# A change to a kernel

A Trainium2 kernel in raw Bass for eight cores. Each change is traced through the code before it is run; then its result is given, and at the end why.

## The inputs

From the reference program:

~~~python
kernel_name = 'mk_metaformer_d1_conv_nhwc384_1a5eb8'
_drawn_inputs = setup_inputs
def setup_inputs(seed: int = 0):
    np.random.seed(seed)
    _w = jnp.asarray
    def _rec_inputs():
        import jax
        import jax.numpy as jnp
        _gk = jax.random.key(seed)
        x = -0.0005963 + 1.001 * jax.random.normal(jax.random.fold_in(_gk, 1), (8, 32, 32, 384), jnp.float32)
        return x
    x = _rec_inputs()
    def _L0_conv_setup():
        import jax, jax.numpy as jnp
        import numpy as np
        B, H, W, DIM = (8, 32, 32, 384)
        HEAD_DIM = 32
        NUM_HEADS = DIM // HEAD_DIM
        ATTN_DIM = NUM_HEADS * HEAD_DIM
        GP_NUM = 20
        key = jax.random.key(seed)
        k1, k2, k3, k4 = jax.random.split(key, 4)
        x = jax.random.normal(k1, (B, H, W, DIM), dtype=jnp.float32)
        W_qkv = jax.random.normal(k2, (DIM, 3 * ATTN_DIM), dtype=jnp.float32) * DIM ** (-0.5)
        gp_w = jax.random.normal(k3, (GP_NUM, DIM), dtype=jnp.float32) * DIM ** (-0.5)
        t_param = jnp.ones((1,), dtype=jnp.float32)
        W_proj = jax.random.normal(k4, (ATTN_DIM, DIM), dtype=jnp.float32) * ATTN_DIM ** (-0.5)
        return {'x': x, 'W_qkv': W_qkv, 'gp_w': gp_w, 't_param': t_param, 'W_proj': W_proj}
    _L0_conv_all = _L0_conv_setup()
    _L0_conv_in = {k: v for k, v in _L0_conv_all.items() if k in ('W_qkv', 'gp_w', 't_param', 'W_proj', )}
    del _L0_conv_all
    def _L0_ffn_setup():
        import jax, jax.numpy as jnp
        import numpy as np
        D_MODEL = 384
        D_FF = 1536
        key = jax.random.key(seed)
        k_x, k1, k2, k3, k4 = jax.random.split(key, 5)
        std = 0.02
        return {'x': jax.random.normal(k_x, (16, 2048, D_MODEL), dtype=jnp.float32), 'c_fc_1': std * jax.random.normal(k1, (1536, 32), dtype=jnp.float32), 'c_fc_2': std * jax.random.normal(k2, (1, 12), dtype=jnp.float32), 'c_proj_1': std * jax.random.normal(k3, (32, 1536), dtype=jnp.float32), 'c_proj_2': std * jax.random.normal(k4, (12, 1), dtype=jnp.float32)}
    _L0_ffn_all = _L0_ffn_setup()
    _L0_ffn_in = {k: v for k, v in _L0_ffn_all.items() if k in ('c_fc_1', 'c_fc_2', 'c_proj_1', 'c_proj_2', )}
    del _L0_ffn_all
    return {
        "x": x,
        "L0_conv_W_qkv": _L0_conv_in["W_qkv"],
        "L0_conv_gp_w": _L0_conv_in["gp_w"],
        "L0_conv_t_param": _L0_conv_in["t_param"],
        "L0_conv_W_proj": _L0_conv_in["W_proj"],
        "L0_ffn_c_fc_1": _L0_ffn_in["c_fc_1"],
        "L0_ffn_c_fc_2": _L0_ffn_in["c_fc_2"],
        "L0_ffn_c_proj_1": _L0_ffn_in["c_proj_1"],
        "L0_ffn_c_proj_2": _L0_ffn_in["c_proj_2"],
    }
def setup_inputs(seed=0):
    import zlib
    import numpy as np
    out = dict(_drawn_inputs(seed))
    spreads = {}
    factors = {'L0_conv_gp_w': 8.0,
     'L0_ffn_c_fc_1': 8.0,
     'L0_ffn_c_fc_2': 8.0,
     'L0_ffn_c_proj_1': 8.0,
     'L0_ffn_c_proj_2': 8.0}
    for name, (base, spread) in spreads.items():
        noise = np.random.default_rng([zlib.crc32(name.encode()), seed]).standard_normal(out[name].shape)
        drawn = base * np.exp(spread * noise) if base else spread * noise
        out[name] = jnp.asarray(drawn.astype(out[name].dtype))
    for name, factor in factors.items():
        out[name] = (out[name] * factor).astype(out[name].dtype)
    return out
~~~

## The kernel

This version passes the check below. Parts that the changes do not touch are left out, as marked.

~~~python
from contextlib import ExitStack
import concourse.bass as bass
from concourse import mybir
F32 = mybir.dt.float32
F32R = mybir.dt.float32r
ALU = mybir.AluOpType
ACT = mybir.ActivationFunctionType
X = mybir.AxisListType.X
P = 128
CORES = 8
TOK, DIM = 1024, 384
HEAD_DIM, GP_NUM, FF = 32, 20, 1536
HEADS = DIM // HEAD_DIM
HG = P // HEAD_DIM
GROUPS = HEADS // HG
KC = DIM // P
TT = TOK // P
CH = 512
NC = TOK // CH
KRON = 32
KIN = DIM // KRON
FB = FF // P
NT = HG * TT
SCALE = float(HEAD_DIM) ** -0.5
SPLIT = 3 * HEAD_DIM
AUG = SPLIT + 2
TILES = HEADS * TT
LAG = 13
AV_LAG = 2
AV_RUN = 2
RING, COPIES, VALUES, G_SLOTS = 6, 3, 4, 2
AV_PARTS = P // HEAD_DIM
AV_W = TOK // AV_PARTS
PIECES = 4
PIECE = TOK // PIECES
S_BANK, ST_BANK, GG_BANK, AV_BANK, SIDE_BANK = 0, 2, 4, 6, 7
CHUNK = 2
CHUNKS = TT // CHUNK
CW = CHUNK * P
TILE_BANKS = (0, 2)
Z_BANK, H_BANKS, P_BANK = 4, (1, 5, 6, 7), 3
PAIRS, HIDDEN = FB // 2, 12
WIDE = DIM + KRON
BY_HAND = 2
DRAIN = TILES - LAG
FILL = LAG - 1
assert FILL % 3 == 0
LOGIT_BANKS = (SIDE_BANK, AV_BANK)
WARM = (12, 4, 6)
QK0 = (("q", 0), ("k", 0), ("k", 1), ("q", 1))
def qk0_count(what, half):
    return QK0.index((what, half)) + 1
def qk0_bank(what, half):
    return 6 * half + (what == "k")
def xt_bank(t):
    return t if t < 6 else t - 4
def over(first, steps, pieces=6):
    return tuple(first + i * steps // pieces for i in range(pieces))
def every_other(first, steps, pieces=6):
    return tuple(first + 2 * (i * steps // pieces) for i in range(pieces))
def scores_first(s):
    return LAG < s <= TILES and s % 2 == 0
SIDE = [
    ("v", 0, 0, over(0, 2)), ("g", 0, 0, (2,)), ("g", 0, 1, (4,)), ("v", 0, 1, over(2, 4)),
    ("q", 1, 0, over(5, 4)), ("lse", 0, 0, (9,)), ("q", 1, 1, over(9, 4)), ("logit", 1, 0, (14,)), ("logit", 1, 1, (16,)),
    ("lse", 1, 0, (17,)), ("k", 1, 0, every_other(18, 2)), ("k", 1, 1, every_other(22, 2)), ("lse", 2, 0, (25,)),
    ("v", 1, 0, every_other(26, 3)), ("g", 1, 0, (32,)), ("lse", 3, 0, (33,)), ("g", 1, 1, (34,)),
    ("v", 1, 1, every_other(36, 3)), ("lse", 4, 0, (41,)), ("q", 2, 0, every_other(42, 2)),
    ("q", 2, 1, every_other(46, 2)), ("lse", 5, 0, (49,)), ("k", 2, 0, every_other(50, 2)),
    ("k", 2, 1, every_other(54, 2)), ("lse", 6, 0, (57,)), ("logit", 2, 0, (58,)), ("logit", 2, 1, (60,)),
    ("v", 2, 0, every_other(62, 2)), ("lse", 7, 0, (65,)), ("g", 2, 0, (66,)), ("g", 2, 1, (68,)),
    ("v", 2, 1, every_other(70, 2)), ("lse", 8, 0, (73,)),
    ("proj", 0, 0, (74, 74)), ("proj", 0, 1, (76, 76)), ("proj", 0, 2, (78, 78)), ("proj", 0, 3, (80, 80)), ("lse", 9, 0, (81,)),
    ("proj", 1, 4, (82, 82, 84, 84)), ("proj", 1, 5, (86, 86, 88, 88)), ("lse", 10, 0, (89,)),
    ("proj", 1, 6, (90, 90, 92, 92)), ("proj", 1, 7, (94, 94, 96, 96)), ("lse", 11, 0, (97,)),
    ("proj", 2, 0, (100, 100)), ("proj", 2, 1, (104, 104)),
]
W_PART_STEPS, FC1_AT = 7, 9
X_PART_AT, X_PART_STEPS = 18, 7
GW_EXP, GW_SUM, GW_NORM = (1, 18, 62), (2, 19, 63), (3, 20, 64)
FILL_TURNS = 6
SPLIT_FROM = {("q", 2): 48, ("k", 2): 52}
TAKE_Z, TAKE_MLP = (4, 9, 15), (8, 14, 20)
FOLDED = TT - CHUNK
PROJECT_AT, BACK_AT = (3, 5, 8), (11, 17, 23)
TURN_AT = {5: (2, 3), 10: (4,), 11: (5,), 16: (6,), 17: (7,)}
OUT_AT = {9: (0, 1, 2), 15: (3, 4, 5), 21: (6, 7, 8)}
STEPS = TILES + LAG + AV_LAG + 2
def s_bank(s):
    return (S_BANK, GG_BANK, ST_BANK)[s % 3] if s < FILL else S_BANK
def s_at(step):
    return [s for s in range(TILES) if (max(s - 2, 0) if s <= FILL else s - 1) == step]
def st_bank(j):
    return ST_BANK if j <= DRAIN else (ST_BANK, GG_BANK, S_BANK)[(j - 1 - DRAIN) % 3]
def gg_bank(j):
    return GG_BANK if j <= DRAIN else (GG_BANK, S_BANK, ST_BANK)[(j - DRAIN) % 3]
def side_turn(what, g, part):
    return [item[:3] for item in SIDE].index((what, g, part))
def shares():
    return [(g, t) for what, g, t, _ in SIDE if what == "proj"]
def share_of(g):
    return ((0,), (0, 1), (1,))[g]
def side_bank(turn):
    return AV_BANK if turn < FILL_TURNS and turn % 2 else SIDE_BANK
def turns_before(turn):
    return sum(side_bank(n) == side_bank(turn) for n in range(turn))
def side_done(what, g, part):
    return SIDE[side_turn(what, g, part)][3][-1] + 1
def split_step(what, g, piece):
    if g == 0:
        return side_done(what, g, piece // 2)
    return max(side_done(what, g, piece // 2) + 1 + piece % 2, SPLIT_FROM.get((what, g), 0) + piece)
def splits_at(step):
    return [(what, g, piece) for what in "qkg" for g in range(GROUPS) for piece in range(PIECES)
            if (g > 0 or what == "g") and split_step(what, g, piece) == step]
def metaformer_layer(nc, x, w_qkv, w_proj, w_proj_last, gp_blocks, t_param, fc1, fc2, p1, p2_blocks, p2, out):
    x_t = x.rearrange("(t p) c -> t p c", p=P)
    out_t = out.rearrange("(t p) c -> t p c", p=P)
    with ExitStack() as ctx:
        def sb(name, shape, dt=F32):
            return ctx.enter_context(nc.sbuf_tensor(name, shape, dt))
        def sem(name):
            return ctx.enter_context(nc.semaphore(name))
        wqkv = sb("wqkv", [P, GROUPS, 3, KC, P])
        wproj = sb("wproj", [P, KC, WIDE])
        gpb = sb("gpb", [P, GROUPS, HG * GP_NUM])
        fc1_s = sb("fc1_s", [P, FF], F32R)
        w_last = sb("w_last", [P, WIDE])
        f2_s = sb("f2_s", [P, KIN])
        p1_s = sb("p1_s", [P, FB, KRON])
        p2_s, p2_row = sb("p2_s", [P, DIM]), sb("p2_row", [P, KIN])
        f2_sum, f2_mean = sb("f2_sum", [P, 1]), sb("f2_mean", [P, 1])
        w_sum, w_mean = sb("w_sum", [P, KC]), sb("w_mean", [P, KC])
        ident = sb("ident", [P, P])
        fold, fold_half = sb("fold", [P, KRON]), sb("fold_half", [P, 2, KRON])
        tpar = sb("tpar", [P, 8])
        minus_half, minus_one = sb("minus_half", [P, 1]), sb("minus_one", [P, 1])
        eps1, eps2 = sb("eps1", [P, 1]), sb("eps2", [P, 1])
        y = sb("y", [P, TT, WIDE])
        xn_t = sb("xn_t", [P, KC, TOK])
        attn_t = sb("attn_t", [P, GROUPS, TOK])
        x_stats_s = sb("x_stats_s", [P, TT, 8])
        x_var, x_rstd = sb("x_var", [P, TT]), sb("x_rstd", [P, TT])
        y_stats_s = sb("y_stats_s", [P, TT, 8])
        ones = sb("ones", [P, (AUG - SPLIT) * HG * TOK // P])
        y_var, y_rstd = sb("y_var", [P, TT]), sb("y_rstd", [P, TT])
        z_s = sb("z_s", [P, CHUNKS, CW], F32R)
        mean_part = sb("mean_part", [P, TT])
        q_src, kg_src = sb("q_src", [P, TOK]), sb("kg_src", [P, TOK])
        q_hi, q_lo = sb("q_hi", [P, TOK], F32R), sb("q_lo", [P, TOK], F32R)
        k_hi, k_lo = sb("k_hi", [P, TOK], F32R), sb("k_lo", [P, TOK], F32R)
        g_hi, g_lo = sb("g_hi", [P, TOK], F32R), sb("g_lo", [P, TOK], F32R)
        q_st = sb("q_st", [AUG, HG, TOK], F32R)
        k_st = sb("k_st", [AUG, HG, TOK], F32R)
        ga_st = sb("ga_st", [SPLIT, G_SLOTS, TOK], F32R)
        gb_st = sb("gb_st", [SPLIT, G_SLOTS, TOK], F32R)
        gw = sb("gw", [P, NT, HEAD_DIM])
        gmax, gsum, grec = sb("gmax", [P, NT]), sb("gsum", [P, NT]), sb("grec", [P, NT])
        v_s = sb("v_s", [P, 2, TOK])
        neg_s = sb("neg_s", [P, COPIES, TOK])
        neg_max, row_sum = sb("neg_max", [P, TILES]), sb("row_sum", [P, TILES])
        log_sum, neg_lse = sb("log_sum", [P, TILES]), sb("neg_lse", [P, TILES])
        lse_hi, lse_lo = sb("lse_hi", [TT, P], F32R), sb("lse_lo", [TT, P], F32R)
        attn = sb("attn", [P, RING, TOK])
        csum, crec = sb("csum", [P, TILES]), sb("crec", [P, TILES])
        vc = sb("vc", [P, VALUES, HEAD_DIM])
        o_s = sb("o_s", [P, 2, AV_W])
        attn_flat = attn[:, :, :].rearrange("p r n -> p (r n)")
        xn = attn_flat[:, 0:TT * DIM].rearrange("p (t c) -> p t c", c=DIM)
        fc1_raw = attn_flat[:, TT * DIM:TT * DIM + FF]
        hidden_s = attn_flat[:, 0:HIDDEN * CH].rearrange("p (f n) -> p f n", n=CH)
        w_work = attn_flat[:, 0:3 * TOK]
        w_blocks = w_work[:, 0:KC * DIM].rearrange("p (k j i) -> p k j i", k=KC, i=KIN)
        w_rows = w_work[:, 0:KC * DIM].rearrange("p (a i) -> p a i", i=KIN)
        w_halves = w_work[:, KC * DIM:KC * DIM + 6 * KC * KRON].rearrange("p (a i) -> p a i", i=6)
        w_thirds = w_work[:, KC * DIM + 6 * KC * KRON:KC * DIM + 9 * KC * KRON].rearrange("p (a i) -> p a i", i=3)
        w_pair = w_work[:, KC * DIM + 9 * KC * KRON:KC * DIM + 10 * KC * KRON]
        z4 = g_hi[:, :].rearrange("p (t r j) -> p t r j", r=P // KRON, j=KRON)
        x_work = wqkv[:, 0, :, :, :].rearrange("p w k n -> p (w k n)")
        x_blocks = x_work[:, 0:DIM].rearrange("p (j i) -> p j i", i=KIN)
        x_halves = x_work[:, DIM:DIM + 6 * KRON].rearrange("p (j i) -> p j i", i=6)
        x_thirds = x_work[:, DIM + 6 * KRON:DIM + 9 * KRON].rearrange("p (j i) -> p j i", i=3)
        x_pair = x_work[:, DIM + 9 * KRON:DIM + 10 * KRON]
        part_s = q_src[:, 0:2 * WIDE].rearrange("p (i c) -> p i c", c=WIDE)
        mlp_part = o_s
        spread = kg_src[:, 0:2 * DIM].rearrange("p (i j k) -> p i j k", i=2, k=KIN)
        ps = ctx.enter_context(nc.psum_tensor("ps", [P, 8, CH], F32))
        def wide(bank):
            return ps[:, bank:bank + NC, :].rearrange("p a n -> p (a n)")
        x_loaded = [sem(f"x_loaded{i}") for i in range(TT)]
        qk0_in, qkv_in, v_in, fc1_in = sem("qk0_in"), sem("qkv_in"), sem("v_in"), sem("fc1_in")
        gp_in, weights_in, t_in = sem("gp_in"), sem("weights_in"), sem("t_in")
        last_attn = [sem(f"last_attn{c}") for c in range(AV_PARTS)]
        last_in, centred_ok, x_part_ok, x_part_step = (
            sem("last_in"), sem("centred_ok"), sem("x_part_ok"), sem("x_part_step"))
        first_in, wproj_in, w_part_step, wide_ok = sem("first_in"), sem("wproj_in"), sem("w_part_step"), sem("wide_ok")
        ident_ok, const_ok, ones_ok = sem("ident_ok"), sem("const_ok"), sem("ones_ok")
        t_neg, t_exp, t_act, t_dve, fc1_ok = sem("t_neg"), sem("t_exp"), sem("t_act"), sem("t_dve"), sem("fc1_ok")
        x_stat, x_var_ok, x_rstd_ok, xn_ok, xt_mm, xt_ok = (
            sem("x_stat"), sem("x_var_ok"), sem("x_rstd_ok"), sem("xn_ok"), sem("xt_mm"), sem("xt_ok"))
        qk0_mm, qk0_hi, qk0_lo, q0_whole = sem("qk0_mm"), sem("qk0_hi"), sem("qk0_lo"), sem("q0_whole")
        logit0_mm, logit0_ok = sem("logit0_mm"), sem("logit0_ok")
        side_mm, side_free, alt_free = sem("side_mm"), sem("side_free"), sem("alt_free")
        split_hi, q_split, k_split, g_split = sem("split_hi"), sem("q_split"), sem("k_split"), sem("g_split")
        stacked = [sem(f"stacked{h}") for h in range(HG)]
        g_stacked = [sem(f"g_stacked{h}") for h in range(G_SLOTS)]
        g_exp, g_rec, g_ok = sem("g_exp"), sem("g_rec"), sem("g_ok")
        s_mm, s_max, s_exp, s_log, lse_ok, lse_hi_ok = (
            sem("s_mm"), sem("s_max"), sem("s_exp"), sem("s_log"), sem("lse_ok"), sem("lse_hi_ok"))
        lse_in = [sem(f"lse_in{h}") for h in range(HG)]
        st_mm, st_exp, gg_mm, a_ok = sem("st_mm"), sem("st_exp"), sem("gg_mm"), sem("a_ok")
        c_ok, vc_ok, av_mm, av_ev = sem("c_ok"), sem("vc_ok"), sem("av_mm"), sem("av_ev")
        attn_in = [sem("attn_in0"), sem("attn_in1")]
        part_ok = sem("part_ok")
        pj_mm, y_ok, y_stat, y_var_ok, y_rstd_ok = (
            sem("pj_mm"), sem("y_ok"), sem("y_stat"), sem("y_var_ok"), sem("y_rstd_ok"))
        z_hi_ok, z4_ok, z_mm, z_ok = sem("z_hi_ok"), sem("z4_ok"), sem("z_mm"), sem("z_ok")
        h_mm, h_ok, p_mm, p_ev, e_mm = sem("h_mm"), sem("h_ok"), sem("p_mm"), sem("p_ev"), sem("e_mm")
        out_ok, spread_ok, fold_ok, last_vc_ok = sem("out_ok"), sem("spread_ok"), sem("fold_ok"), sem("last_vc_ok")
        stored = sem("stored")
        dve_step, pool_step = sem("dve_step"), sem("pool_step")
        def wait_turn(engine, what, g, part):
            engine.wait_ge(side_mm, side_turn(what, g, part) + 1)
        def wait_taken(engine, what, g, part):
            turn = side_turn(what, g, part)
            engine.wait_ge(freed(turn), turns_before(turn) + 1)
        def freed(turn):
            return side_free if side_bank(turn) == SIDE_BANK else alt_free
        def stacked_by(hd):
            g, h = divmod(hd, HG)
            return 6 * 16 * (g + 1) - (3 * 16 if h == 0 else 0)
        def turns_at(s):
            return [item[:3] for item in SIDE if item[3][-1] + 1 == s]
        block = ctx.enter_context(nc.Block())
        @block.sync
        def _(sp):
            for t in range(0, TT, 2):
                sp.dma_start(y[:, t, 0:DIM], x_t[t]).then_inc(x_loaded[t], 16)
            sp.wait_ge(const_ok, 2)
            sp.dma_start(k_st[SPLIT:AUG, :, :].bitcast(F32), ones[:, :]).then_inc(ones_ok, 16)
            for t in (TT - 2, TT - 1):
                sp.wait_ge(x_loaded[t], 16)
            sp.dma_start(wqkv[:, 0, 2, :, :], w_qkv[:, 0, 2, :, :]).then_inc(v_in, 16)
            sp.dma_start(fc1_raw, fc1).then_inc(fc1_in, 16)
            sp.dma_start(f2_s[:, :], fc2).then_inc(wproj_in, 16)
            sp.dma_start(wproj[:, :, 0:DIM], w_proj).then_inc(wproj_in, 16)
            sp.dma_start(wqkv[:, 1, :, :, :], w_qkv[:, 1, :, :, :]).then_inc(qkv_in, 16)
            def stack(parts, dst, rows, slot, signal, places=range(3)):
                for r in places:
                    sp.dma_start(dst[HEAD_DIM * r:HEAD_DIM * (r + 1), slot, :].bitcast(F32),
                                 parts[r][rows, :].bitcast(F32)).then_inc(signal, 16)
            def rows_of(hd):
                return slice(HEAD_DIM * (hd % HG), HEAD_DIM * (hd % HG + 1))
            def stack_q(hd, places=range(3)):
                stack((q_hi, q_hi, q_lo), q_st, rows_of(hd), hd % HG, stacked[hd % HG], places)
            def stack_k(hd, places=range(3)):
                stack((k_hi, k_lo, k_hi), k_st, rows_of(hd), hd % HG, stacked[hd % HG], places)
            def restack_q(hd):
                sp.wait_ge(q_split, hd // HG)
                sp.wait_ge(st_mm, TT * (hd - HG + 1))
                stack_q(hd)
            def restack_k(hd):
                sp.wait_ge(k_split, hd // HG)
                stack_k(hd)
            def stack_g(hd):
                sp.wait_ge(g_split, hd // HG + 1)
                if hd >= G_SLOTS:
                    sp.wait_ge(gg_mm, TT * (hd - G_SLOTS + 1))
                stack((g_hi, g_hi, g_lo), ga_st, rows_of(hd), hd % G_SLOTS, g_stacked[hd % G_SLOTS])
                stack((g_hi, g_lo, g_hi), gb_st, rows_of(hd), hd % G_SLOTS, g_stacked[hd % G_SLOTS])
            def load_lse(hd):
                for r, part in enumerate((lse_hi, lse_lo)):
                    if r == 0:
                        sp.wait_ge(lse_hi_ok, hd + 1)
                    else:
                        wait_taken(sp, "lse", hd, 0)
                    sp.dma_start(q_st[SPLIT + r:SPLIT + r + 1, hd % HG, :].bitcast(F32).rearrange("o (t n) -> o t n", n=P),
                                 part[:, :].bitcast(F32)).then_inc(lse_in[hd % HG], 16)
            def load_attn(hd):
                sp.wait_ge(av_ev, hd + 1)
                for c in range(BY_HAND * P // AV_W if hd == HEADS - 1 else 0, AV_PARTS):
                    sp.dma_start(attn_t[rows_of(hd), hd // HG, c * AV_W:(c + 1) * AV_W],
                                 o_s[HEAD_DIM * c:HEAD_DIM * (c + 1), hd % 2, :]).then_inc(last_attn[c] if hd == HEADS - 1 else attn_in[hd % 2], 16)
            def load_last(_):
                sp.wait_ge(wide_ok, 1)
                for c in range(AV_PARTS):
                    sp.dma_start(w_last[HEAD_DIM * c:HEAD_DIM * (c + 1), DIM:WIDE],
                                 wproj[P - HEAD_DIM:P, KC - 1, DIM:WIDE]).then_inc(last_in, 16)
            def stack_first_q(half, signal):
                cols = slice(half * CH, (half + 1) * CH)
                sp.wait_ge(qk0_hi, qk0_count("q", half))
                for r, part in enumerate((q_hi, q_hi, q_lo)):
                    if part is q_lo:
                        sp.wait_ge(qk0_lo, qk0_count("q", half))
                    sp.dma_start(q_st[HEAD_DIM * r:HEAD_DIM * (r + 1), 0, cols].bitcast(F32),
                                 part[rows_of(0), cols].bitcast(F32)).then_inc(signal, 16)
            def stack_both(hd):
                stack_q(hd)
                stack_k(hd)
# ... lines 300 to 312 left out
            for hd in range(HEADS):
# ... lines 314 to 318 left out
                jobs.append((max(split_step("g", g, PIECES - 1) + (1.5 if g > 0 else 1.1),
                                  TT * (hd - G_SLOTS) + TT + LAG + 0.5), stack_g, hd))
                jobs.append((SIDE[side_turn("lse", hd, 0)][3][0] + 1.2, load_lse, hd))
                jobs.append((TT * hd + TT + LAG + AV_LAG + 0.7, load_attn, hd))
            jobs.append((LAG + 0.4, load_last, 0))
# ... lines 324 to 326 left out
            def store(a, b):
                sp.dma_start(out_t[a:b].rearrange("t p c -> p t c"), y[:, a:b, 0:DIM]).then_inc(stored, 16)
# ... lines 329 to 361 left out
            def rest_of_fc1(r):
                rows_r = slice(KRON * r, KRON * (r + 1))
                pool.tensor_tensor(fc1_s[rows_r, :], attn_flat[rows_r, TT * DIM:TT * DIM + FF],
                                   fc1_s[rows_r, :].bitcast(F32), ALU.subtract).then_inc(fc1_ok, 1)
            splits = [0]
            def split(whole, hi, lo, piece, done):
                cols = slice(piece * PIECE, (piece + 1) * PIECE)
                pool.tensor_copy(hi[:, cols], whole[:, cols]).then_inc(split_hi, 1)
                splits[0] += 1
                pool.wait_ge(split_hi, splits[0])
                last = pool.tensor_tensor(lo[:, cols], whole[:, cols], hi[:, cols].bitcast(F32), ALU.subtract)
                if piece == PIECES - 1:
                    last.then_inc(done, 1)
# ... lines 375 to 416 left out
            def weigh_g(g, these):
                n = these.stop - these.start
                pool.tensor_tensor(gw[:, these, 0:GP_NUM], gw[:, these, 0:GP_NUM],
                                   grec[:, these].unsqueeze(2).broadcast_to([P, n, GP_NUM]), ALU.mult).then_inc(g_ok, 1)
# ... lines 421 to 501 left out
        def _(act):
# ... lines 503 to 510 left out
            def take_x(t):
                act.wait_ge(xt_mm, t + 1)
                act.copy(xn_t[:, :, t * P:(t + 1) * P],
                         ps[:, xt_bank(t), 0:DIM].rearrange("p (k n) -> p k n", k=KC)).then_inc(xt_ok, 1)
            def take_qk0(what, part):
                half = slice(part * CH, (part + 1) * CH)
                act.wait_ge(qk0_mm, qk0_count(what, part))
                if what == "q":
                    act.mul(q_hi[:, half], ps[:, qk0_bank("q", part), :], SCALE).then_inc(qk0_hi, 1)
                else:
                    act.copy(k_hi[:, half], ps[:, qk0_bank("k", part), :]).then_inc(qk0_hi, 1)
            def take_q0_whole(half):
                act.wait_ge(qk0_lo, qk0_count("q", half))
                act.mul(q_src[:, half * CH:(half + 1) * CH], ps[:, qk0_bank("q", half), :], SCALE).then_inc(q0_whole, 1)
# ... lines 525 to 538 left out
            def exp_g(these):
                act.activation(gw[:, these, 0:GP_NUM], gw[:, these, 0:GP_NUM], ACT.Exp, scale=tpar[:, 6:7]).then_inc(g_exp, 1)
# ... lines 541 to 545 left out
            def side(what, g, part):
                half = slice(part * CH, (part + 1) * CH)
                if what in ("logit", "lse") or (what, g, part) == ("g", 0, 1):
                    return
                wait_turn(act, what, g, part)
# ... lines 551 to 568 left out
                elif what == "proj":
                    n = shares().index((g, part))
                    if n == 0:
                        act.wait_ge(q_split, GROUPS - 1)
                        wait_taken(act, "logit", GROUPS - 1, 1)
                    if n >= 2:
                        act.wait_ge(part_ok, n - 1)
                    act.copy(part_s[:, n % 2, :], side_ps[:, 0:WIDE]).then_inc(done, 1)
            def log_sums(hd):
                cols = slice(TT * hd, TT * (hd + 1))
                act.wait_ge(s_exp, TT * (hd + 1))
                act.activation(log_sum[:, cols], row_sum[:, cols], ACT.Ln).then_inc(s_log, 1)
            def exp_products(j):
                act.wait_ge(st_mm, j + 1)
                if j == 0:
                    act.wait_ge(wide_ok, 1)
                    act.wait_ge(xt_mm, TT)
                if j == 3:
                    act.wait_ge(fc1_ok, 3)
                if j >= RING:
                    act.wait_ge(av_mm, j - RING + 1)
                act.activation(attn[:, j % RING, :], wide(st_bank(j)), ACT.Exp).then_inc(st_exp, 1)
            for s in range(STEPS):
# ... lines 592 to 610 left out
                if s in GW_EXP:
# ... lines 612 to 614 left out
                    else:
                        for part in range(NC):
                            wait_taken(act, "logit", g, part)
                    exp_g(slice(NT // 2 if g == 0 else 0, NT))
            act.preload_act_table(ACT.Gelu)
            def take_z(c):
                act.wait_ge(z_mm, CHUNK * (c + 1))
                act.copy(z_s[:, c, :], ps[:, Z_BANK, 0:CW]).then_inc(z_ok, 1)
            def gelu(q):
                act.wait_ge(h_mm, q + 1)
                if q >= HIDDEN:
                    act.wait_ge(p_mm, (q - HIDDEN) // 2 + 1)
                act.activation(hidden_s[:, q % HIDDEN, :], ps[:, H_BANKS[q % len(H_BANKS)], :], ACT.Gelu).then_inc(h_ok, 1)
            def take_mlp(c):
                act.wait_ge(p_mm, (c + 1) * KC)
                if c == 1:
                    for part in range(BY_HAND * P // AV_W, AV_PARTS):
                        act.wait_ge(last_attn[part], 16)
                if c >= 2:
                    act.wait_ge(e_mm, CHUNK * (c - 1))
                act.copy(mlp_part[:, c % 2, :], ps[:, P_BANK, 0:CW]).then_inc(p_ev, 1)
# ... lines 636 to 644 left out
        def _(pe):
            pe.wait_ge(ident_ok, 1)
            def transpose_x(t):
                pe.wait_ge(xn_ok, t + 1)
                if xt_bank(t) != t:
                    pe.wait_ge(xt_ok, xt_bank(t) + 1)
                for k in range(KC):
                    mm = pe.transpose(ps[:, xt_bank(t), k * P:(k + 1) * P], xn[:, t, k * P:(k + 1) * P], ident[:, :])
                mm.then_inc(xt_mm, 1)
            def qk0(what, first):
                if what == "q" and first == 0:
                    pe.wait_ge(qk0_in, 16)
                pe.wait_ge(xt_ok, first + 2)
                tok, at = slice(first * P, (first + 2) * P), first * P % CH
                for k in range(KC):
                    mm = pe.matmul(ps[:, qk0_bank(what, first * P // CH), at:at + 2 * P], wqkv[:, 0, "qk".index(what), k, :],
                                   xn_t[:, k, tok], start=(k == 0), stop=(k == KC - 1))
                if at + 2 * P == CH:
                    mm.then_inc(qk0_mm, 1)
            def keep_awake(n):
                for _ in range(n):
                    pe.matmul(ps[:, TT - 1, 0:P], ident[:, :], ident[:, :], start=True, stop=True)
# ... lines 667 to 680 left out
            def logits(g, part, bank):
                w = HG * GP_NUM
                for i in range(4):
                    t = 4 * part + i
                    mm = pe.matmul(ps[:, bank, i * w:(i + 1) * w], q_src[:, t * P:(t + 1) * P], gpb[:, g, :],
                                   start=True, stop=True)
                return mm
# ... lines 688 to 693 left out
            def side(turn, what, g, part, piece, pieces):
# ... lines 695 to 709 left out
                elif what == "v":
                    if turn == side_turn("v", 0, 0) and piece == 0:
                        pe.wait_ge(v_in, 16)
                    for n in range(4 * KC * piece // pieces, 4 * KC * (piece + 1) // pieces):
                        i, k = divmod(n, KC)
                        t = 4 * part + i
                        mm = pe.matmul(side_ps[:, i * P:(i + 1) * P], xn_t[:, k, t * P:(t + 1) * P],
                                       wqkv[:, g, 2, k, :],
                                       start=(k == 0), stop=(k == KC - 1))
                elif what == "logit":
                    if part == 0:
                        wait_taken(pe, "q", g, 1)
# ... lines 722 to 794 left out
            def project_early(t):
                rows = slice(0, P - HEAD_DIM)
                if t == 0:
                    for n in range(2):
                        pe.wait_ge(attn_in[n], 16 * AV_PARTS * (HEADS // 2 - n))
                    pe.wait_ge(st_exp, TILES)
                else:
                    pe.wait_ge(a_ok, TILES - 1)
                pe.matmul(ps[:, TILE_BANKS[t], 0:WIDE], attn_t[rows, KC - 1, t * P:(t + 1) * P], wproj[rows, KC - 1, :],
                          start=True, stop=False)
# ... lines 805 to 842 left out
            def project(t):
                if t >= len(TILE_BANKS):
                    pe.wait_ge(y_ok, t - len(TILE_BANKS) + 1)
                here, tok = ps[:, TILE_BANKS[t % len(TILE_BANKS)], 0:WIDE], slice(t * P, (t + 1) * P)
                alone = (1, t) in shares()
                if not alone:
                    pe.matmul(here, attn_t[:, 1, tok], wproj[:, 1, :], start=True, stop=False)
                pe.wait_ge(last_attn[t * P // AV_W], 16)
                pe.matmul(here, attn_t[:, KC - 1, tok], wproj[:, KC - 1, :], start=alone, stop=True).then_inc(pj_mm, 1)
            def project_last(t):
                if t == 0:
                    pe.wait_ge(av_ev, HEADS)
                    pe.wait_ge(last_in, 16 * AV_PARTS)
                c, i = divmod(t * P, AV_W)
                rows = slice(HEAD_DIM * c, HEAD_DIM * (c + 1))
                pe.matmul(ps[:, TILE_BANKS[t % len(TILE_BANKS)], 0:WIDE], o_s[rows, (HEADS - 1) % 2, i:i + P], w_last[rows, :],
                          start=False, stop=True).then_inc(pj_mm, 1)
            def turn(t):
                pe.wait_ge(z4_ok, t + 1)
                c, i = divmod(t, CHUNK)
                if i == 0 and c > 0:
                    pe.wait_ge(z_ok, c)
                pe.transpose(ps[:, Z_BANK, i * P:(i + 1) * P], z4[:, t, :, :].rearrange("p r j -> p (r j)").bitcast(F32),
                             ident[:, :]).then_inc(z_mm, 1)
            def hidden_pair(q):
                c, n = divmod(q, PAIRS)
                if n == 0:
                    pe.wait_ge(z_ok, c + 1)
                if q >= len(H_BANKS):
                    pe.wait_ge(h_ok, q - len(H_BANKS) + 1)
                for i in range(2):
                    f = 2 * n + i
                    mm = pe.matmul(ps[:, H_BANKS[q % len(H_BANKS)], i * CW:(i + 1) * CW], fc1_s[:, f * P:(f + 1) * P],
                                   z_s[:, c, :], start=True, stop=True)
                mm.then_inc(h_mm, 1)
            def mlp_out(r):
                c, n = divmod(r, KC)
                pe.wait_ge(h_ok, 2 * r + 2)
                if n == 0 and c > 0:
                    pe.wait_ge(p_ev, c)
                for i in range(4):
                    pair, half = 2 * r + i // 2, i % 2
                    mm = pe.matmul(ps[KRON * i:KRON * (i + 1), P_BANK, 0:CW], p1_s[:, 4 * n + i, :],
                                   hidden_s[:, pair % HIDDEN, half * CW:(half + 1) * CW], start=(n == 0), stop=(n == KC - 1))
                mm.then_inc(p_mm, 1)
# ... lines 888 to 901 left out
            def stay_awake(n):
                for _ in range(n):
                    pe.matmul(ps[:, H_BANKS[1], :], fc1_s[:, 0:P], fc1_s[:, 0:CH], start=True, stop=True)
# ... lines 905 to 929 left out
        def _(dve):
            steps = [0]
            def mark(ins):
                steps[0] += 1
                ins.then_inc(dve_step, 1)
            def settle():
                dve.wait_ge(dve_step, steps[0])
            def step(ins):
                mark(ins)
                settle()
            def norm_x(t):
                dve.wait_ge(x_rstd_ok, t + 1)
                dve.tensor_scalar(xn[:, t, :], y[:, t, 0:DIM], x_stats_s[:, t, 6:7], x_rstd[:, t:t + 1],
                                  ALU.subtract, ALU.mult).then_inc(xn_ok, 1)
# ... lines 944 to 956 left out
            def rest_of_qk0(n):
                what, part = QK0[n]
                half, side_ps = slice(part * CH, (part + 1) * CH), ps[:, qk0_bank(what, part), :]
                dve.wait_ge(qk0_hi, n + 1)
                if what == "q":
                    dve.scalar_tensor_tensor(q_lo[:, half], side_ps, SCALE, q_hi[:, half].bitcast(F32),
                                             ALU.mult, ALU.subtract).then_inc(qk0_lo, 1)
                else:
                    dve.tensor_tensor(k_lo[:, half], side_ps, k_hi[:, half].bitcast(F32),
                                      ALU.subtract).then_inc(qk0_lo, 1)
            def sum_g(these):
                step(dve.tensor_reduce(gsum[:, these], gw[:, these, 0:GP_NUM], X, ALU.add))
                dve.reciprocal(grec[:, these], gsum[:, these]).then_inc(g_rec, 1)
            def take_logits(part, bank, taken):
                w = NT // 2
                these = slice(w * part, w * (part + 1))
                logits = ps[:, bank, 0:w * GP_NUM].rearrange("p (a m) -> p a m", m=GP_NUM)
                step(dve.tensor_reduce(gmax[:, these], logits, X, ALU.max))
                dve.tensor_tensor(gw[:, these, 0:GP_NUM], logits,
                                  gmax[:, these].unsqueeze(2).broadcast_to([P, w, GP_NUM]),
                                  ALU.subtract).then_inc(taken, 1)
            def take_logits0(part):
                dve.wait_ge(logit0_mm, part + 1)
                take_logits(part, LOGIT_BANKS[part], logit0_ok)
# ... lines 981 to 998 left out
            def side(what, g, part):
                turn = side_turn(what, g, part)
                side_ps, done = ps[:, side_bank(turn), :], freed(turn)
                if what == "logit":
                    wait_turn(dve, what, g, part)
                    take_logits(part, side_bank(turn), done)
                elif (what, g, part) == ("g", 0, 1):
                    wait_turn(dve, what, g, part)
                    dve.tensor_copy(kg_src[:, part * CH:(part + 1) * CH], side_ps).then_inc(done, 1)
                elif what == "lse":
                    wait_turn(dve, what, g, part)
                    if g > 0:
# ... lines 1011 to 1047 left out
            def z_hi(t):
                dve.wait_ge(y_rstd_ok, t + 1)
                dve.tensor_scalar(z4[:, t, 0:2, :], y[:, t, DIM:WIDE].unsqueeze(1).broadcast_to([P, 2, KRON]),
                                  y_rstd[:, t:t + 1], None, ALU.mult).then_inc(z_hi_ok, 1)
            def z_lo(t):
                dve.wait_ge(z_hi_ok, t + 1)
                dve.scalar_tensor_tensor(z4[:, t, 2:4, :], y[:, t, DIM:WIDE].unsqueeze(1).broadcast_to([P, 2, KRON]),
                                         y_rstd[:, t:t + 1], z4[:, t, 0:2, :].bitcast(F32),
                                         ALU.mult, ALU.subtract).then_inc(z4_ok, 1)
# ... lines 1057 to 1089 left out
def kernel(x, L0_conv_W_qkv, L0_conv_gp_w, L0_conv_t_param, L0_conv_W_proj,
# ... lines 1091 to 1094 left out
    def rows(w):
        w = np.asarray(w)
        return np.ascontiguousarray(w.reshape(-1, P, w.shape[1]).transpose(1, 0, 2))
# ... lines 1098 to 1104 left out
    arrays = {
# ... lines 1106 to 1108 left out
        "w_proj_last": np.ascontiguousarray(np.tile(np.asarray(L0_conv_W_proj)[DIM - HEAD_DIM:], (AV_PARTS, 1))),
        "gp_blocks": blocks.reshape(P, GROUPS, HG * GP_NUM),
        "t_param": np.ascontiguousarray(np.broadcast_to(np.asarray(L0_conv_t_param).reshape(1, 1), (P, 1))),
        "fc1": np.ascontiguousarray(np.tile(np.asarray(L0_ffn_c_fc_1).T, (4, 1))),
# ... lines 1113 to 1120 left out
    args = [nc.dram_tensor(name, a.shape, mybir.dt.from_np(a.dtype), kind="ExternalInput").ap()
            for name, a in in_maps[0].items()]
    args.append(nc.dram_tensor("out", (TOK, DIM), F32, kind="ExternalOutput").ap())
# ... lines 1124 to 1127 left out
~~~

## The check

Each version is built for the chip and then run in the instruction-level simulator with its race detector on. The run must end, and the outputs must be finite and agree with the reference within bounds. A version can fail by a data race, a semaphore race, a deadlock, NaN or inf, wrong values, a read of memory that it has not written, or a refusal by the build. The simulator fills memory that was never written with NaN and refuses most reads of bytes that still belong to an earlier tile.

## Change 1, to the kernel above

~~~diff
--- before.py
+++ after.py
@@ -61,8 +61,8 @@
 def scores_first(s):
     return LAG < s <= TILES and s % 2 == 0
 SIDE = [
-    ("v", 0, 0, over(0, 2)), ("g", 0, 0, (2,)), ("g", 0, 1, (4,)), ("v", 0, 1, over(2, 4)),
-    ("q", 1, 0, over(5, 4)), ("lse", 0, 0, (9,)), ("q", 1, 1, over(9, 4)), ("logit", 1, 0, (14,)), ("logit", 1, 1, (16,)),
+    ("v", 0, 0, over(0, 2)), ("g", 0, 0, (2,)), ("g", 0, 1, (4,)), ("v", 0, 1, over(3, 3)),
+    ("q", 1, 0, over(6, 3)), ("lse", 0, 0, (9,)), ("q", 1, 1, over(10, 3)), ("logit", 1, 0, (14,)), ("logit", 1, 1, (16,)),
     ("lse", 1, 0, (17,)), ("k", 1, 0, every_other(18, 2)), ("k", 1, 1, every_other(22, 2)), ("lse", 2, 0, (25,)),
     ("v", 1, 0, every_other(26, 3)), ("g", 1, 0, (32,)), ("lse", 3, 0, (33,)), ("g", 1, 1, (34,)),
     ("v", 1, 1, every_other(36, 3)), ("lse", 4, 0, (41,)), ("q", 2, 0, every_other(42, 2)),
~~~

### Trace

1. Diff, line by line.
 - `("v", 0, 1, over(2, 4))` becomes `over(3, 3)`: steps of the six pieces of turn 3, which reads `xn_t` and `wqkv[:, 0, 2]` and writes one side bank.
 - `("q", 1, 0, over(5, 4))` becomes `over(6, 3)`: turn 4.
 - `("q", 1, 1, over(9, 4))` becomes `over(10, 3)`: turn 6.
 - The order of the list, the number of items and all names stay. No semaphore, buffer or shape changes.

2. The steps by hand, with `first + i * steps // pieces`, i = 0..5.
 - v01 before: 2,2,3,4,4,5. After: 3,3,4,4,5,5.
 - q10 before: 5,5,6,7,7,8. After: 6,6,7,7,8,8.
 - q11 before: 9,9,10,11,11,12. After: 10,10,11,11,12,12.
 There are still six pieces each, and the last step is 5, 8 and 12 as before.

3. What depends on the last step? `side_done` returns `[3][-1] + 1`: 6, 9 and 13, unchanged. `turns_at(s)` also tests `item[3][-1] + 1 == s`, so the consumers' turns come at the same steps. `split_step("q", 1, piece)` uses `side_done`, so the splits of group 1 stay at max(9 + 1 + piece % 2, ...) for pieces 0 and 1, and 14 and 15 for pieces 2 and 3. The schedules of evacuation and splitting do not move.

4. What depends on the first step? In the printed lines, `jobs.append((SIDE[side_turn("lse", hd, 0)][3][0] + 1.2, load_lse, hd))` takes the first step, but of "lse" items only; these are untouched, with head 0 at 9. The indices in `side_turn` come from list position, so turns 3, 4 and 6 keep their numbers.

5. Does `side_mm` still count in turn order? `wait_turn` asks for `side_turn + 1`, so the turns must finish in list order. The ends are v00 at 1, g00 at 2, g01 at 4, v01 at 5, q10 at 8, lse0 at 9, q11 at 12, logit10 at 14. They rise strictly, hence the count 1..8 still names the right turn. The TensorE page has matmuls completing in program order, so the increments also complete in that order.

6. Do two turns now overlap in one bank? `side_bank` gives `AV_BANK` to odd turns below 6: g00 (1), v01 (3), lse0 (5). All others printed here use `SIDE_BANK`.
 - AV: g00 at 2, v01 at 3..5, lse0 at 9.
 - SIDE: v00 at 0..1, g01 at 4, q10 at 6..8, q11 at 10..12, logit at 14.
 No turn begins before the previous one in its bank has issued its last piece; the gaps grow. g01 at step 4 falls between v01's pieces, as it did before, but bank 7 differs from bank 6, so its `start` cannot clear v01's has_written bits.

7. Are the reuse waits still the right ones? `wait_taken` uses `turns_before(turn) + 1` on the bank's own counter, and this is computed from positions. For v01 the number of earlier AV turns is 1 (g00); for q10 the earlier SIDE turns are 2; for q11 they are 3. Unchanged. The PE lines that place the first-piece wait lie in the partly left-out `side`; the diff leaves them alone.

8. Inside v01, do the pieces still cover the tile? `range(4 * KC * piece // pieces, ...)` with 12 matmuls and 6 pieces gives 0..1, 2..3, up to 10..11. The accumulation over k straddles pieces: piece 1 covers n = 2 (i = 0, k = 2) and n = 3 (i = 1, k = 0). Pieces run in order, so i = 0 closes before the `start` of i = 1 in that bank. Rightly accumulated.

9. Can the later start deadlock? PE's moved instructions go later by at most a step or so, never past the step of their last piece. A consumer of a turn waits only for the turn's full increment on the last piece, whose step is unchanged. The moved waits depend on earlier turns: v01 at step 3 needs g00's evacuation, whose matmuls end in step 2; q11 at step 10 needs q10, issued by step 8 and taken in `turns_at(9)`. No new backward edge appears.

10. Did some other PE instruction lean on a wait that has now moved later? Between the old and new first steps PE runs scores in banks 0 to 5 and lse0 in bank 6. lse0 follows v01 in both orders; q11's wait concerns bank 7, which lse0 does not touch. `v_in` is waited for at `turn == side_turn("v", 0, 0)`, before v01. The scores' own waits are left out, but they write other banks.

11. Later overwrites of inputs: `x_work` reuses `wqkv[:, 0]` from `X_PART_AT` = 18, well after v01's unchanged last step 5; its exact waits are left out, and the end of turn 3 that such a wait can name has not moved.

12. Forecast: only the starts of three turns move, inside unchanged ends and order. The riskiest new access is q11's first write to bank 7 in step 10; it stays behind q10's evacuation through PE's first-piece wait in the partly left-out `side`. A pass is expected.

Verdict before the run: it passes the check (chance of passing: 95 in 100).

### Result

The version passed the check. It also gave the right result on a Trainium2 chip.

## Why change 1 passed

A near version failed with a data race:

~~~text
PsumBankConflict: PSUM bank conflict (core 0): Activation READ(ps) and the earlier PE WRITE(ps) both use PSUM bank 7, partitions 0-31, and nothing orders them: the earlier instruction is PE instruction #126 and engine Activation is only synchronized with PE instructions through #120.
Prior Instruction I-2179 :  PE Matmult out=[dt.float32@ps_set+3968:[[4096, 128], [1, 128]]] in=[dt.float32@wqkv_set+1024:[[3456, 128], [1, 128]], dt.float32@xn_t_set+2944:[[3072, 128], [1, 128]]] start_tensor_calc=False stop_tensor_calc=True tile_size=(128, 128) tile_position=(0, 0)  update:S[side_mm]++1
[cut]
~~~

From that version to this one:

~~~diff
--- before.py
+++ after.py
@@ -62,6 +62,6 @@
     return LAG < s <= TILES and s % 2 == 0
 SIDE = [
-    ("v", 0, 0, over(0, 2)), ("g", 0, 0, (2,)), ("v", 0, 1, over(3, 3)), ("g", 0, 1, (4,)),
-    ("q", 1, 0, over(7, 2)), ("lse", 0, 0, (9,)), ("q", 1, 1, over(10, 3)), ("logit", 1, 0, (14,)), ("logit", 1, 1, (16,)),
+    ("v", 0, 0, over(0, 2)), ("g", 0, 0, (2,)), ("g", 0, 1, (4,)), ("v", 0, 1, over(3, 3)),
+    ("q", 1, 0, over(6, 3)), ("lse", 0, 0, (9,)), ("q", 1, 1, over(10, 3)), ("logit", 1, 0, (14,)), ("logit", 1, 1, (16,)),
     ("lse", 1, 0, (17,)), ("k", 1, 0, every_other(18, 2)), ("k", 1, 1, every_other(22, 2)), ("lse", 2, 0, (25,)),
     ("v", 1, 0, every_other(26, 3)), ("g", 1, 0, (32,)), ("lse", 3, 0, (33,)), ("g", 1, 1, (34,)),
~~~

`side_mm` is one counter, and `wait_turn` asks for `side_turn(what, g, part) + 1`, a position in `SIDE`. The code's rule is therefore that turns must finish on PE in list order. Here the last steps are 1, 2, 4, 5, 8, 9, 12, 14, strictly rising, so g01 brings the count to 3 and v01 to 4. `over(3, 3)` still ends at 5, and g01 at 4 stands before it in the list. The TensorE page's in-order matmul completion then makes each count name its turn.

The near version listed `("v", 0, 1, over(3, 3)), ("g", 0, 1, (4,))`. There v01 was turn 2 in bank 7 and its reader waited for 3, but g01, then turn 3 in bank 6, ended a step earlier and made the count 3. The message's PE write fits v01's last matmul: 3968 = 7 × 512 + 384 is bank 7 with i = 3, and `xn_t` offset 2944 = 2 × 1024 + 7 × 128 is k = 2, t = 7. It carries `S[side_mm]++1`, yet Activation was ordered only through #120, likely g01's last matmul. Swapping the two items restores list order and puts g01 in bank 7 and v01 in bank 6.

The trace in hindsight. Step 5 decided it: the strictly rising last steps keep each `side_mm` count with its turn, the very thing the near version broke. Recounted: the piece lists of step 2, the splits at 10, 11, 14 and 15 in step 3, the 1, 2 and 3 earlier turns of step 7, and the coverage of 12 matmuls in step 8 all hold. Steps 7, 9 and 12 rest on left-out lines of PE's `side` for the wait before a bank is reused, and step 11 on the left-out waits before `x_work` is written. The passing run settles these doubts for this schedule. Step 12 ranks the bank-7 reuse by q11 as riskiest; the near run points instead at the end order of g01 and v01.

To carry over. When pieces of work that share one counting semaphore are respread or reordered, check that their last pieces still finish in the order by which the waiters number them, since the count does not tell which turn raised it.
